# A change to a kernel

A Trainium2 kernel in raw Bass. Each change is traced through the code before it is run; then its result is given, and at the end why.

## The inputs

From the reference program:

~~~python
kernel_name = 'mk_decoder_postln_d4_seqx_r8_060aa7'
~~~

The reference program's inputs, by name, type and shape:

~~~text
x: float32 [32, 128, 128]
ctx_1024: float32 [32, 77, 128]
mask_SxS2_fk1: float32 [128, 77]
mask_BxSxS2_ik0: int32 [32, 128, 77]
L0_attn_Wq: float32 [128, 128]
L0_attn_Wk: float32 [128, 128]
L0_attn_Wv: float32 [128, 128]
L0_attn_Wo: float32 [128, 128]
L0_xattn_Wq1: float32 [8, 128, 16]
L0_xattn_Wk1: float32 [8, 128, 16]
L0_xattn_Wv1: float32 [8, 128, 16]
L0_xattn_Wo1: float32 [128, 128]
L0_xattn_Wq2: float32 [8, 128, 16]
L0_xattn_Wk2: float32 [8, 128, 16]
L0_xattn_Wv2: float32 [8, 128, 16]
L0_xattn_Wo2: float32 [128, 128]
L0_xattn_E1: float32 [64, 128]
L0_xattn_D1: float32 [128, 64]
L0_xattn_E2: float32 [64, 128]
L0_xattn_D2: float32 [128, 64]
L0_xattn_g1: float32 [128]
L0_xattn_b1: float32 [128]
L0_xattn_g2: float32 [128]
L0_xattn_b2: float32 [128]
L0_xattn_g3: float32 [128]
L0_xattn_b3: float32 [128]
L0_ffn_Wr: float32 [128, 32]
L0_ffn_br: float32 [32]
L0_ffn_Wg_s: float32 [128, 64]
L0_ffn_bg_s: float32 [64]
L0_ffn_Wu_s: float32 [128, 64]
L0_ffn_bu_s: float32 [64]
L0_ffn_Wd_s: float32 [64, 128]
L0_ffn_bd_s: float32 [128]
L0_ffn_Wg: float32 [32, 128, 64]
L0_ffn_bg: float32 [32, 64]
L0_ffn_Wu: float32 [32, 128, 64]
L0_ffn_bu: float32 [32, 64]
L0_ffn_Wd: float32 [32, 64, 128]
L0_ffn_bd: float32 [32, 128]
L1_attn_w_q: float32 [16, 128, 64]
L1_attn_w_k: float32 [16, 128, 64]
L1_attn_w_v: float32 [16, 128, 64]
L1_attn_w_o: float32 [1024, 128]
L1_xattn_Wq: float32 [128, 128]
L1_xattn_bq: float32 [128]
L1_xattn_Wk: float32 [128, 128]
L1_xattn_bk: float32 [128]
L1_xattn_Wv: float32 [128, 128]
L1_xattn_bv: float32 [128]
L1_xattn_Wo: float32 [128, 128]
L1_xattn_bo: float32 [128]
L1_ffn_w1_w: float32 [512, 128]
L1_ffn_w1_s: float32 [512]
L1_ffn_w2_w: float32 [512, 128]
L1_ffn_w2_s: float32 [512]
L1_ffn_h1_w: float32 [512, 512]
L1_ffn_h1_s: float32 [512]
L1_ffn_h2_w: float32 [512, 512]
L1_ffn_h2_s: float32 [512]
L1_ffn_w3_w: float32 [128, 512]
L1_ffn_w3_s: float32 [128]
L2_attn_Wq: float32 [128, 128]
L2_attn_bq: float32 [128]
L2_attn_Wk: float32 [128, 128]
L2_attn_bk: float32 [128]
L2_attn_Wv: float32 [128, 128]
L2_attn_bv: float32 [128]
L2_attn_Wp: float32 [128, 128]
L2_attn_bp: float32 [128]
L2_xattn_Wq: float32 [128, 128]
L2_xattn_bq: float32 [128]
L2_xattn_Wk: float32 [128, 128]
L2_xattn_bk: float32 [128]
L2_xattn_Wv: float32 [128, 128]
L2_xattn_bv: float32 [128]
L2_xattn_Wo: float32 [128, 128]
L2_xattn_bo: float32 [128]
L2_ffn_gate_W: float32 [8, 128]
L2_ffn_w1_e: float32 [8, 128, 512]
L2_ffn_w3_e: float32 [8, 128, 512]
L2_ffn_w2_e: float32 [8, 512, 128]
L2_ffn_w1_s: float32 [8, 128, 64]
L2_ffn_w3_s: float32 [8, 128, 64]
L2_ffn_w2_s: float32 [8, 64, 128]
L3_attn_Wq: float32 [128, 128]
L3_attn_bq: float32 [128]
L3_attn_Wk: float32 [128, 128]
L3_attn_bk: float32 [128]
L3_attn_Wv: float32 [128, 128]
L3_attn_bv: float32 [128]
L3_attn_Wo: float32 [128, 128]
L3_attn_bo: float32 [128]
L3_attn_rel_emb: float32 [511, 8]
L3_xattn_Wq: float32 [128, 128]
L3_xattn_Wk: float32 [128, 128]
L3_xattn_Wv: float32 [128, 128]
L3_xattn_Wo: float32 [128, 128]
L3_ffn_integration_weight: float32 [128]
L3_ffn_mu: float32 [128]
L3_ffn_router_w1: float32 [128, 32]
L3_ffn_router_b1: float32 [32]
L3_ffn_router_w2: float32 [32, 8]
L3_ffn_router_b2: float32 [8]
L3_ffn_halt_w1: float32 [128, 32]
L3_ffn_halt_b1: float32 [32]
L3_ffn_halt_w2: float32 [32, 1]
L3_ffn_halt_b2: float32 [1]
L3_ffn_expert_w1: float32 [8, 256, 64]
L3_ffn_expert_b1: float32 [8, 64]
L3_ffn_expert_w2: float32 [8, 64, 384]
L3_ffn_expert_b2: float32 [8, 384]
L3_ffn_shared_w1: float32 [256, 64]
L3_ffn_shared_b1: float32 [64]
L3_ffn_shared_w2: float32 [64, 384]
L3_ffn_shared_b2: float32 [384]
L3_ffn_shared_weight: float32 []
L3_ffn_refine_w1: float32 [128, 256]
L3_ffn_refine_b1: float32 [256]
L3_ffn_refine_w2: float32 [256, 128]
L3_ffn_refine_b2: float32 [128]
~~~

## The kernel

This version passes the check below. Parts that the changes do not touch are left out, as marked.

~~~python
from contextlib import ExitStack
import numpy as np
import concourse.bass as bass
from concourse import mybir
F32 = mybir.dt.float32
BF16 = mybir.dt.bfloat16
I32 = mybir.dt.int32
U32 = mybir.dt.uint32
ALU = mybir.AluOpType
ACT = mybir.ActivationFunctionType
AX = mybir.AxisListType
ENG = mybir.EngineType
P = 128
NB = 4
NG = 2
G = range(NG)
T = NB * P
KC = 77
EPS = 1e-5
L0A, L0X, L0F, L1A, L1X, L1F, L2A, L2X, L2F, L3A, L3X, L3F = range(12)
# ... lines 21 to 33 stand in the diff
    ctx = ExitStack()
    with ctx:
        def sb(name, shape, dt=F32):
            return ctx.enter_context(nc.sbuf_tensor(name, shape, dt))
        ps = ctx.enter_context(nc.psum_tensor("ps", [P, 8, T], F32))
        sems = []
        def signal(name, events):
            s = ctx.enter_context(nc.semaphore(name))
            sems.append(s)
            return Signal(s, events)
        def dma_sem(name):
            return ctx.enter_context(nc.semaphore(name))
        def pairs(keys, n=G):
            return [(k, i) for k in keys for i in n]
        x_tok = [sb(f"x_tok{g}", [P, NB, P]) for g in G]
        xT = [sb(f"xT{g}", [P, T]) for g in G]
        y_tok = [sb(f"y_tok{g}", [P, NB, P]) for g in G]
# ... lines 51 to 56 left out
        mask_i = sb("mask_i", [P, NG * NB, KC], I32)
        const = sb("const", [P, cols["const"]["_width"]])
# ... lines 59 to 67 stand in the diff
        arena = [sb(f"arena{k}", [P, ARENA[k]]) for k in range(2)]
        def w_loaded(L):
            s = w_even_loaded if L % 2 == 0 else w_odd_loaded
            return s.sem, 16 * s[L]
        def W(L, name, rows=P):
            o, r, c = cols[L][name]
            t = w_first[L] if L in (L0A, L0X) else (w_even if L % 2 == 0 else w_odd)
            return t[0:r, o:o + c]
        def C(name):
            o, r, c = cols["const"][name]
            return const[0:r, o:o + c]
        ident = C("ident")
        class Carve:
            def __init__(self, k, base=None, start=0):
                self.t, self.o = (arena[k] if base is None else base), start
            def take(self, n, rows=P):
                a = self.t[0:rows, self.o:self.o + n]
                self.o += n
                assert self.o <= self.t.shape[1], self.o
                return a
# ... lines 88 to 93 stand in the diff
        ctx_loaded = signal("ctx_loaded", [])
        stored = signal("result_stored", [])
# ... lines 96 to 105 left out
        def bank(k):
            return ps[:, k, :]
        def bcast(a, n):
            return a.rearrange("p (m o) -> p m o", o=1).to_broadcast([a.shape[0], a.shape[1], n])
# ... lines 110 to 117 left out
        def pe_hold(k, n):
            for _ in range(n):
                nc.tensor.matmul(bank(k), ones_bf[:, :], ones_bf[:, :].rearrange("p (r k) -> p r k", r=1)
                                 .to_broadcast([P, 4, P]), start=True, stop=True)
# ... lines 122 to 126 left out
        def dve_moments(dve, key, g):
# ... lines 128 to 134 left out
        def dve_normalise(dve, key, g, out):
            dve.wait_ge(rstd_ready.sem, rstd_ready[key, g])
            for b in range(NB):
                i = nc.vector.tensor_scalar(out[:, b, :], y_tok[g][:, b, :], mean_var[g][:, b, 0:1],
                                            rstd[g][:, b:b + 1], ALU.subtract, ALU.mult)
            i.then_inc(x_ready.sem, 1)
        def dve_sum(dve, key, g, residual=None, twice=False):
# ... lines 142 to 155 left out
        def dve_norm(dve, key, g, residual=None, twice=False):
            dve_sum(dve, key, g, residual, twice)
            dve_normalise(dve, key, g, y_tok[g] if key in ("x1", "x2", "x3") else x_tok[g])
# ... lines 159 to 203 left out
                nc.tensor.matmul(ps[:, j % 2, 0:P], C("causal"), a_f[j % 3][:, P:2 * P], start=True, stop=True)
                for k in range(2):
                    mm = nc.tensor.matmul(bank(2 + 2 * (j % 2) + k), C("causal"), a_kv[j % 2][:, k * T:(k + 1) * T],
                                          start=True, stop=True)
# ... lines 208 to 400 left out
            def hidden(g):
                pe.wait_ge(xT_ready.sem, xT_ready["x2", g])
                if g == 0:
                    pe.wait_ge(x_M_ready.sem, 1)
                nc.tensor.matmul(bank(4 + g), x_M[0], x_yT[g], start=True, stop=True).then_inc(x_hp.sem, 1)
            def down(g):
                pe.wait_ge(x_hs.sem, x_hs[g])
                for b in range(NB):
                    mm = nc.tensor.matmul(ps[:, 6 + g, b * P:(b + 1) * P], x_h[g][:, b * P:(b + 1) * P], x_M[1],
                                          start=True, stop=True)
                mm.then_inc(sub_ready.sem, 1)
# ... lines 412 to 482 left out
            dve.wait_ge(res_ready.sem, res_ready["x3", g])
# ... lines 484 to 581 left out
        def split3(src, dst):
# ... lines 583 to 591 left out
        def pe_turn_result(pe, key, g, copied, subT):
            pe.wait_ge(copied.sem, copied[g])
            for b in range(NB):
                mm = nc.tensor.transpose(ps[:, 6 + g, b * P:(b + 1) * P], subT[g][:, b * P:(b + 1) * P], ident)
            mm.then_inc(sub_ready.sem, 1)
# ... lines 597 to 607 left out
        f_bdf = c.take(P, 96)
# ... lines 609 to 626 stand in the diff
            pe_turn_state(pe, L0X, g)
            pe.wait_ge(xT_ready.sem, xT_ready[L0X, g])
# ... lines 629 to 631 left out
            mm.then_inc(f_route.sem, 1)
        def pe_l0f(pe):
            def turn_weights(g):
                pe.wait_ge(f_split.sem, f_split[g])
                for b in range(NB):
                    mm = nc.tensor.transpose(bank(4 + g)[0:96, 0:T // 2].bitcast(BF16)[:, b * P:(b + 1) * P],
                                             f_w3[g][:, b, :, :].rearrange("p s e -> p (s e)"), ident_bf[:, :])
                mm.then_inc(f_turn.sem, 1)
            def gate_up(g, p):
                i = FP.index((g, p))
                rows = P if p < 16 else 64
# ... lines 643 to 650 left out
            def down(g, p):
                i = FP.index((g, p))
                rows = P if p < 16 else 64
# ... lines 654 to 666 left out
            def spread(g, p):
                if p == 0:
                    pe.wait_ge(f_wc.sem, f_wc[g])
                i = FP.index((g, p))
                if p >= 1:
                    pe.wait_ge(f_wtd.sem, f_wtd[g, p - 1])
                nc.tensor.matmul(bank(4 + g), expand[:, p * P:(p + 1) * P], f_wT3[g], start=True, stop=True)\
                    .then_inc(f_sp.sem, 1)
            for i, (g, p) in enumerate(FP):
# ... lines 676 to 682 left out
                if i == NP + 2:
                    pe_turn_result(pe, L0F, 0, f_copied, f_sT)
# ... lines 685 to 693 stand in the diff
        def act_l0f_affinity(act):
            act_copy_state(act, L0X, 0, xT[0][:, :])
            act_affinity(act, 0)
        def act_l0f(act):
            def weights(g):
                act.wait_ge(f_turn.sem, f_turn[g])
                nc.scalar.activation(f_wT3[g], bank(4 + g)[0:96, 0:T // 2].bitcast(BF16), ACT.Copy)\
                    .then_inc(f_wc.sem, 1)
            for i, (g, p) in enumerate(FP):
                rows = P if p < 16 else 64
# ... lines 704 to 707 left out
                act.wait_ge(f_gu.sem, f_gu[g, p])
# ... lines 709 to 746 left out
        def dve_l0f(dve):
# ... lines 748 to 753 left out
            for i, (g, p) in enumerate(FP):
                rows = P if p < 16 else 64
# ... lines 756 to 938 left out
            def result(g):
                act.wait_ge(b_acc.sem, b_acc[8 * g + 7])
                nc.scalar.activation(b_sub_T[g], bank(6 + g), ACT.Copy).then_inc(b_copied.sem, 1)
# ... lines 942 to 1018 left out
        U = range(16)
# ... lines 1020 to 1098 left out
                mm = nc.tensor.transpose(ps[0:nk, 4 + h // 4, (h % 4) * P:(h % 4 + 1) * P], m["P"][u % 3][:, h, :],
                                         ident)
# ... lines 1101 to 1168 left out
            nc.gpsimd.tensor_tensor(m["P"][u % 3], m["P"][u % 3], bcast(m["sum"][u % 3], m["nk"]), ALU.mult)\
# ... lines 1170 to 1616 left out
                    mm = nc.tensor.matmul(bank(6 + g), W(L1F, "w3")[:, k * P:(k + 1) * P], g_h[g][:, k, :],
                                          start=(k == 0), stop=(k == 3))
# ... lines 1619 to 1643 left out
                nc.scalar.activation(g_sT[g], bank(6 + g), ACT.Identity, scale=W(L1F, "w3s")).then_inc(g_copied.sem, 1)
        def dve_l1f_scales(dve):
            dve.wait_ge(*w_loaded(L1F))
            nc.vector.tensor_scalar(g_s1h, W(L1F, "w1s"), 0.5, None, ALU.mult)
            nc.vector.drain()
            nc.vector.tensor_tensor(g_s12, g_s1h, W(L1F, "w2s"), ALU.mult)
# ... lines 1650 to 1756 left out
        def pool_l2a(pool):
            pool_context_zero(pool, L2X)
            for g in G:
# ... lines 1760 to 1765 stand in the diff
        e_idx = [c.take(NB * 8).bitcast(U32).rearrange("p (b e) -> p b e", b=NB) for g in G]
# ... lines 1767 to 1793 stand in the diff
            nc.vector.drain()
# ... lines 1795 to 1805 left out
        def pe_l2f_route(pe, g):
            if g == 0:
# ... lines 1808 to 1899 stand in the diff
            nc.vector.tensor_reduce(e_m[g], lgp, AX.X, ALU.max)
            nc.vector.drain()
            nc.vector.tensor_tensor(e_lg[g], lgp, bcast(e_m[g], 8), ALU.subtract).then_inc(e_sub.sem, 1)
        def dve_l2f_weights(dve, g):
            dve.wait_ge(e_exp.sem, e_exp[g])
# ... lines 1905 to 1907 left out
            nc.vector.drain()
# ... lines 1909 to 1956 stand in the diff
        r_mm = signal("r_position_terms", range(RB))
# ... lines 1958 to 1961 left out
        def pe_l3a(pe):
            pe.wait_ge(*w_loaded(L3A))
            for g in G:
# ... lines 1965 to 1967 left out
                pe.wait_ge(xT_ready.sem, xT_ready[L2F, g])
# ... lines 1969 to 2072 left out
            def spread(c):
                if c >= 2:
                    dve.wait_ge(r_mm.sem, r_mm[4 * (c - 2) + 3])
                q = R["q2"].rearrange("p (b t) -> p t b", b=NG * NB)[:, 16 * c:16 * c + 16, :]
                msk = C("head8").rearrange("p (t b h) -> p t b h", t=1, b=1).to_broadcast([P, 16, NG * NB, 16])
                nc.vector.tensor_tensor(R["Q"][c % 2], q.rearrange("p t (b o) -> p t b o", o=1)
                                        .to_broadcast([P, 16, NG * NB, 16]), msk, ALU.mult).then_inc(r_q.sem, 1)
# ... lines 2080 to 2214 left out
                pe.wait_ge(i_taken.sem, i_taken["hidden", s, 5])
# ... lines 2216 to 2247 left out
                    pe.wait_ge(i_taken.sem, i_taken["hidden", s, 4])
# ... lines 2249 to 2322 left out
            def take(item, out, rows=P, f=ACT.Copy, **kw):
                act.wait_ge(i_staged.sem, i_staged[item])
                nc.scalar.activation(out, bank(i_bank[item])[0:rows, :], f, **kw).then_inc(i_taken.sem, 1)
            def hidden(s):
                g, it = ST[s]
                for p in range(4):
                    take(("hidden", s, p), i_h[g][p], f=ACT.Gelu, bias=W(L3F, "eb1")[:, p:p + 1])
                take(("hidden", s, 4), i_sh[g][0:64, :], 64, f=ACT.Gelu, bias=W(L3F, "sb1", 64))
                take(("hidden", s, 5), i_hh[g], 32, f=ACT.Gelu, bias=W(L3F, "hb1", 32))
# ... lines 2332 to 2493 left out
                    dve.wait_ge(i_staged.sem, i_staged["spread", g, n])
                    nc.vector.tensor_copy(i_w[g][n] if n < 2 else i_mb[g][n - 2], bank(i_bank["spread", g, n]))\
# ... lines 2496 to 2521 left out
                            pool.wait_ge(i_taken.sem, i_taken["hidden", s, p])
# ... lines 2523 to 2559 left out
        with nc.Block() as block:
            @block.sync
            def _(sp):
                sp.dma_start(const[:, :], dram["const"]).then_inc(const_loaded, 16)
                sp.dma_start(arena[0][0:96, 0:32 * 64], dram["expand"]).then_inc(const_loaded, 16)
                sp.dma_start(arena[1][0:24, 0:8 * P], dram["expand8"]).then_inc(const_loaded, 16)
                for L in (L0A, L0X):
                    sp.dma_start(w_first[L][:, :], dram[f"w{L}"]).then_inc(w_first_loaded, 16)
                for g in G:
                    sp.dma_start(x_in[g][:, :, :], dram["x"][NB * g:NB * g + NB, :, :].rearrange("b t d -> t b d"))\
# ... lines 2570 to 2575 stand in the diff
                nc.vector.memset(ones_bf[:, :], 1.0)
                dve.wait_ge(const_loaded, 48)
# ... lines 2578 to 2583 stand in the diff
            with nc.Block() as block:
                @block.sync
                def _(sp):
# ... lines 2587 to 2591 left out
                    for g in G:
                        sp.wait_ge(sub_read.sem, sub_read[L0A, g])
                        sp.dma_start(x_in[g][:, :, :],
# ... lines 2595 to 2600 stand in the diff
                                sp.wait_ge(res_ready.sem, res_ready[L - 2, 1])
                        t = w_even if L % 2 == 0 else w_odd
                        sp.dma_start(t[:, 0:cols[L]["_width"]], dram[f"w{L}"]).then_inc(w_loaded(L)[0], 16)
                    for g in G:
                        sp.wait_ge(x_ready.sem, x_ready[L3F, g])
                        sp.dma_start(out[bass.ds(NG * NB * step + NB * g, NB), :, :].rearrange("b t d -> t b d"),
                                     x_tok[g][:, :, :]).then_inc(stored.sem, 16)
                    sp.wait_ge(x_loaded.sem, 16 * NG)
                    sp.wait_ge(stored.sem, 16 * NG)
                @block.tensor
                def _(pe):
                    for layer in pe_layers:
                        layer(pe)
                @block.scalar
                def _(act):
                    for layer in act_layers:
                        layer(act)
                @block.vector
                def _(dve):
                    for layer in dve_layers:
                        layer(dve)
                @block.gpsimd
                def _(pool):
                    for layer in pool_layers:
                        layer(pool)
            nc.multi_engine_barrier([ENG.PE, ENG.DVE, ENG.Activation, ENG.Pool, ENG.SP],
                                    sems_to_clear=range(sems[0].num, sems[-1].num + 1))
def arrange(inp):
    f = {k: np.asarray(v) for k, v in inp.items()}
    packs = {}
    def T_(n):
        return f[n].T
    def col(a):
        return a.reshape(-1, 1)
    def rows(a, n=P):
        return np.broadcast_to(a.reshape(1, -1), (n, a.size))
    def heads(n):
        return f[n].transpose(1, 0, 2).reshape(P, -1)
    def spread(n):
        w = f[n].T.reshape(8, 4, 4, P).transpose(1, 0, 2, 3)
        return np.broadcast_to(w[:, None], (4, 4, 8, 4, P)).reshape(P, 4 * P)
    eye = np.eye(P, dtype=np.float32)
    p = np.arange(P)
    packs["const"] = [
# ... lines 2645 to 2650 left out
        ("head8", (p[:, None] // 8 == np.arange(16)[None, :]).astype(np.float32)),
        ("early", np.where(np.arange(16)[None, :] <= p[:, None], 0.0, -1e30).astype(np.float32)),
# ... lines 2653 to 2658 stand in the diff
                ("Wo", T_("L0_attn_Wo"))]
    packs[1] = [
        ("qkv0", np.concatenate([heads("L0_xattn_Wq1"), heads("L0_xattn_Wk1"), heads("L0_xattn_Wv1")], 1)),
        ("qkv1", np.concatenate([heads("L0_xattn_Wq2"), heads("L0_xattn_Wk2"), heads("L0_xattn_Wv2")], 1)),
        ("Wo0", spread("L0_xattn_Wo1")), ("Wo1", spread("L0_xattn_Wo2")),
        ("E1", f["L0_xattn_E1"]), ("D1", T_("L0_xattn_D1")), ("E2", f["L0_xattn_E2"]), ("D2", T_("L0_xattn_D2")),
        *[(f"{v}{k}", rows(f[f"L0_xattn_{v}{k}"])) for k in (1, 2, 3) for v in "gb"],
        *[(f"{v}{k}c", col(f[f"L0_xattn_{v}{k}"])) for k in (1, 2) for v in "gb"],
    ]
    def experts(n):
        return f[n].transpose(1, 0, 2).reshape(P, -1)
    packs[2] = [
        ("Wr", f["L0_ffn_Wr"]), ("br", rows(f["L0_ffn_br"])),
        ("Wg", experts("L0_ffn_Wg")), ("Wu", experts("L0_ffn_Wu")),
        ("Wd", f["L0_ffn_Wd"].reshape(16, P, P).transpose(1, 0, 2).reshape(P, -1)),
        ("Wgs", f["L0_ffn_Wg_s"]), ("Wus", f["L0_ffn_Wu_s"]), ("Wds", f["L0_ffn_Wd_s"]),
        ("bg", f["L0_ffn_bg"].reshape(16, P).T), ("bu", f["L0_ffn_bu"].reshape(16, P).T),
# ... lines 2676 to 2678 left out
    packs[3] = [("Wq", experts("L1_attn_w_q")), ("Wk", experts("L1_attn_w_k")), ("Wv", experts("L1_attn_w_v")),
                ("Wo", f["L1_attn_w_o"].reshape(8, P, P).transpose(1, 0, 2).reshape(P, -1))]
    packs[4] = [(w, T_(f"L1_xattn_{w}")) for w in ("Wq", "Wk", "Wv", "Wo")] + \
# ... lines 2682 to 2687 left out
    packs[5] = [("w1", chunks("L1_ffn_w1_w")), ("w2", chunks("L1_ffn_w2_w")), ("h1", chunks("L1_ffn_h1_w")),
                ("h2", chunks("L1_ffn_h2_w")), ("w3", chunks("L1_ffn_w3_w")),
                *[(f"{n}s", scale(f"L1_ffn_{n}_s")) for n in ("w1", "w2", "h1", "h2", "w3")]]
    packs[6] = [("Wq", f["L2_attn_Wq"]), ("Wkv", np.concatenate([f["L2_attn_Wk"], f["L2_attn_Wv"]], 1)),
                ("Wo", f["L2_attn_Wp"]), ("bq", col(f["L2_attn_bq"])),
                ("bkv", np.concatenate([rows(f["L2_attn_bk"]), rows(f["L2_attn_bv"])], 1)),
                ("bo", rows(f["L2_attn_bp"]))]
    packs[7] = [(w, f[f"L2_xattn_{w}"]) for w in ("Wq", "Wk", "Wv", "Wo")] + \
               [(b, col(f[f"L2_xattn_{b}"])) for b in ("bq", "bk", "bv")] + \
               [("bo", rows(f["L2_xattn_bo"])), ("mask", f["mask_SxS2_fk1"])]
# ... lines 2698 to 2705 stand in the diff
               [("bo", rows(f["L3_attn_bo"])), ("rel", np.concatenate([f["L3_attn_rel_emb"].T] * 16, 0))]
    packs[10] = [(w, T_(f"L3_xattn_{w}")) for w in ("Wq", "Wk", "Wv", "Wo")]
# ... lines 2708 to 2710 left out
    packs[11] = [
        ("iw", col(f["L3_ffn_integration_weight"])), ("mu", col(f["L3_ffn_mu"])),
        ("rw1", f["L3_ffn_router_w1"]), ("rb1", col(f["L3_ffn_router_b1"])),
        ("rw2", f["L3_ffn_router_w2"]), ("rb2", rows(f["L3_ffn_router_b2"])),
        ("hw1", f["L3_ffn_halt_w1"]), ("hb1", col(f["L3_ffn_halt_b1"])),
        ("hw2", np.broadcast_to(f["L3_ffn_halt_w2"], (32, P))), ("hb2", rows(f["L3_ffn_halt_b2"])),
# ... lines 2717 to 2725 left out
    arrays, cols = {}, {}
    for key, items in packs.items():
        at, where, parts = 0, {}, []
# ... lines 2729 to 2734 left out
        cols[key] = where
        arrays["const" if key == "const" else f"w{key}"] = np.ascontiguousarray(np.concatenate(parts, 1))
    arrays["x"] = np.concatenate([f["x"], np.zeros((NG * NB, P, P), np.float32)], 0)
    arrays["ctxT"] = np.ascontiguousarray(f["ctx_1024"].transpose(2, 0, 1).reshape(P, -1))
# ... lines 2739 to 2744 stand in the diff
    import concourse.bacc as bacc
    from concourse.bass_utils import run_bass_kernel_spmd
    arrays, cols = arrange(inputs)
    n = inputs["x"].shape[0]
    nc = bacc.Bacc("TRN2", target_bir_lowering=False, num_devices=1)
    dram = {k: nc.dram_tensor("in_" + k, a.shape, mybir.dt.from_np(a.dtype), kind="ExternalInput").ap()
            for k, a in arrays.items()}
    out = nc.dram_tensor("result", (n, P, P), F32, kind="ExternalOutput").ap()
# ... lines 2753 to 2755 left out
~~~

## The check

Each version is built for the chip and then run in the instruction-level simulator with its race detector on. The run must end, and the outputs must be finite and agree with the reference within bounds. A version can fail by a data race, a semaphore race, a deadlock, NaN or inf, wrong values, a read of memory that it has not written, or a refusal by the build. The simulator fills memory that was never written with NaN and refuses most reads of bytes that still belong to an earlier tile.

## Change 1, to the kernel above

~~~diff
--- before.py
+++ after.py
@@ -21,13 +21,15 @@
 LN_KEYS = [L0A, "x1", "x2", "x3", L0X, L0F, L1A, L1X, L1F, L2A, L2X, L2F, L3A, L3X, L3F]
 NORMS = ([(L0A, 0), (L0A, 1), ("x1", 0), ("x1", 1), ("x2", 0), ("x3", 0), ("x2", 1), (L0X, 0), ("x3", 1), (L0X, 1)]
          + [(k, g) for k in LN_KEYS[5:] for g in G])
-SUBS = [n for n in NORMS if n[0] != L0X]
+SUBS = [n for n in NORMS if n[0] not in (L0X, L2F)]
 TURNS = ([(k, g) for k in ("in", L0A, "x1") for g in range(NG)] + [("x2", 0), ("x2", 1), (L0X, 0), (L0X, 1)]
          + [(k, g) for k in LN_KEYS[5:] if k != L3F for g in range(NG)])
 class Signal:
-    def __init__(self, sem, events):
+    def __init__(self, sem, events, first=0):
         self.sem = sem
-        self.value = {e: n + 1 for n, e in enumerate(events)}
+        self.value = {e: first + n + 1 for n, e in enumerate(events)}
+    def then(self, events):
+        return Signal(self.sem, events, len(self.value))
     def __getitem__(self, event):
         return self.value[event]
 def build(nc, dram, cols, out, steps):
@@ -59,9 +61,10 @@
         expand = sb("expand", [96, 32 * 64], BF16)
         expand8 = sb("expand8", [24, 8 * P], BF16)
         ident_bf = sb("ident_bf", [P, P], BF16)
+        causal_bf = sb("causal_bf", [P, P], BF16)
         ones_bf = sb("ones_bf", [P, P], BF16)
         w_first = [sb(f"w_{L}", [P, cols[L]["_width"]]) for L in (L0A, L0X)]
-        w_even = sb("w_even", [P, max(cols[L]["_width"] for L in range(2, 12, 2))])
+        w_even = sb("w_even", [P, 13832])
         w_odd = sb("w_odd", [P, max(cols[L]["_width"] for L in range(3, 12, 2))])
         x_in = [sb(f"x_in{g}", [P, NB, P]) for g in G]
         ARENA = [9216, 11600]
@@ -88,6 +91,8 @@
         w_first_loaded = dma_sem("first_weights_loaded")
         const_loaded = dma_sem("const_loaded")
         first_x_loaded = dma_sem("first_x_loaded")
+        zeroed = dma_sem("zeroed")
+        rows_cleared = dma_sem("rows_cleared")
         w_even_loaded = signal("even_layer_weights_loaded", range(2, 12, 2))
         w_odd_loaded = signal("odd_layer_weights_loaded", range(3, 12, 2))
         x_loaded = signal("x_loaded", [])
@@ -609,18 +614,18 @@
         f_bd3 = c.take(3 * P // 2, 96).bitcast(BF16).rearrange("p (s d) -> p s d", s=3)
         NP = 17
         FP = [(g, p) for g in G for p in range(NP)]
-        f_route = signal("f_logits", list(G))
-        f_bias = signal("f_logits_biased", list(G))
-        f_tanh = signal("f_tanh", list(G))
-        f_split = signal("f_weights_split", list(G))
-        f_turn = signal("f_weights_turned", list(G))
-        f_wc = signal("f_weights_copied", list(G))
-        f_gu = signal("f_gate_up", FP)
-        f_silu = signal("f_silu", FP)
-        f_hid = signal("f_up_done", FP)
-        f_wtd = signal("f_hidden_weighted", FP)
-        f_down = signal("f_down", FP)
-        f_copied = signal("f_result_copied", list(G))
+        f_route = signal("expert_logits", list(G))
+        f_bias = signal("expert_logits_shifted", list(G))
+        f_tanh = signal("expert_affinities", list(G))
+        f_split = signal("expert_weights_chosen", list(G))
+        f_turn = signal("expert_weights_turned_or_ranked", list(G))
+        f_wc = signal("expert_weights_copied_or_placed", list(G))
+        f_gu = signal("expert_gate_up", FP)
+        f_silu = signal("expert_silu", FP)
+        f_hid = signal("expert_up_done", FP)
+        f_wtd = signal("expert_input_weighted_or_copied", FP)
+        f_down = signal("expert_down", FP)
+        f_copied = signal("expert_result_copied_or_shared_read", list(G))
         def pe_l0f_route(pe, g):
             if g == 0:
                 pe.wait_ge(*w_loaded(L0F))
@@ -685,9 +690,9 @@
             down(*FP[-1])
             pe_turn_result(pe, L0F, 1, f_copied, f_sT)
             nc.tensor.drain().then_inc(layer_done.sem, 1)
-        f_sp = signal("f_weights_spread", [(g, p) for g in G for p in range(16)])
+        f_sp = signal("expert_weights_spread_or_rows_turned", [(g, p) for g in G for p in range(16)])
         f_bd = signal("f_bias_split", [0])
-        f_acc = signal("f_result", list(G))
+        f_acc = signal("expert_result", list(G))
         def act_affinity(act, g):
             act.wait_ge(f_bias.sem, f_bias[g])
             nc.scalar.activation(f_rep[g], f_lg[g], ACT.Tanh, scale=0.5).then_inc(f_tanh.sem, 1)
@@ -1760,6 +1765,7 @@
                 pool_add_bias(pool, L2A, L1F, g, W(L2A, "bo"))
             for g in G:
                 pool_rstd(pool, L2A, g)
+        ET = 15
         c = Carve(0)
         e_lg = [c.take(NB * 8).rearrange("p (b e) -> p b e", b=NB) for g in G]
         e_top = [c.take(NB * 8).rearrange("p (b e) -> p b e", b=NB) for g in G]
@@ -1767,27 +1773,51 @@
         e_idf = [c.take(NB * 8).rearrange("p (b e) -> p b e", b=NB) for g in G]
         e_sel = [c.take(NB * 16).rearrange("p (s b e) -> p s b e", s=2, b=NB) for g in G]
         e_m = [c.take(NB) for g in G]
-        e_w3 = [c.take(NB * 12).bitcast(BF16).rearrange("p (b s e) -> p b s e", b=NB, s=3) for g in G]
-        e_wT3 = [c.take(T // 2, 24).bitcast(BF16) for g in G]
-        e_xw = [c.take(T) for _ in range(2)]
+        e_M = [c.take(NB * 4).bitcast(BF16).rearrange("p (b e) -> p b e", b=NB) for g in G]
+        e_full = c.take(32)
+        e_bef = c.take(8 * 32)
+        e_base = c.take(8)
+        e_at = c.take(NB * 8).rearrange("p (b e) -> p b e", b=NB)
+        e_pick = c.take(2 * NB * 8)
+        e_row = c.take(2 * NB)
+        e_past = c.take(ET * 7)
+        e_own = c.take(ET)
+        e_slot = [c.take(2 * NB).bitcast(I32) for g in G]
+        e_w_row = [c.take(ET).bitcast(I32) for g in G]
+        e_w_col = [c.take(ET).bitcast(I32) for g in G]
+        e_xT = [c.take(T) for _ in range(2)]
         e_sg = [c.take(T) for _ in range(2)]
         e_h = [c.take(T) for _ in range(2)]
-        e_sT = [c.take(T) for g in G]
-        EC = [(g, n) for g in G for n in range(36)]
-        EX = [(g, e) for g in G for e in range(8)]
-        e_route = signal("e_logits", list(G))
-        e_sub = signal("e_logits_less_max", list(G))
-        e_exp = signal("e_exp", list(G))
-        e_split = signal("e_weights_split", list(G))
-        e_turn = signal("e_weights_turned", list(G))
-        e_wc = signal("e_weights_copied", list(G))
-        e_sp = signal("e_weights_spread", EX)
-        e_xs = signal("e_state_weighted", EX)
-        e_gu = signal("e_gate_up", EC)
-        e_silu = signal("e_silu", EC)
-        e_hid = signal("e_hidden", EC)
-        e_down = signal("e_down", EC)
-        e_copied = signal("e_result_copied", list(G))
+        e_o = [c.take(T).rearrange("p (n d) -> p n d", n=4) for _ in range(4)]
+        e_y = [c.take(2 * T).rearrange("p (s b d) -> p s b d", s=2, b=NB) for g in G]
+        c = Carve(0, w_even, cols[L2F]["_width"])
+        e_wx = [c.take(8 * P) for _ in range(4)]
+        e_xs = [c.take(ET * P).rearrange("p (n d) -> p n d", n=ET) for g in G]
+        e_sorted = [nc.dram_tensor(f"sorted_rows{g}", (ET * P, P), F32, kind="Internal").ap() for g in G]
+        e_result = [nc.dram_tensor(f"expert_rows{g}", (ET * P, P), F32, kind="Internal").ap() for g in G]
+        EI = [("s", g, m) for g in G for m in range(4)] + [("t", g, n) for g in G for n in range(ET)]
+        EB = [(g, q) for g in G for q in range(4)]
+        e_route = f_route.then(list(G))
+        e_sub = f_bias.then(list(G))
+        e_exp = f_tanh.then(list(G))
+        e_msk = f_split.then(list(G))
+        e_rank = f_turn.then(list(G))
+        e_pos = f_wc.then(list(G))
+        e_gu = f_gu.then(EI)
+        e_silu = f_silu.then(EI)
+        e_hid = f_hid.then(EI)
+        e_down = f_down.then(EI)
+        e_sr = f_copied.then(list(G))
+        e_tp = f_sp.then(EB)
+        e_tc = f_wtd.then(EB)
+        e_oc = f_acc.then(EB)
+        e_sent = signal("e_rows_sent", [])
+        e_loaded = [signal(f"e_rows_loaded{q}", []) for q in range(4)]
+        e_weights = [signal(f"e_expert_weights{k}", []) for k in range(4)]
+        e_stored = signal("e_expert_rows_stored", [])
+        e_back = signal("e_expert_rows_back", [])
+        def e_tiles(q):
+            return range(4 * q, min(4 * q + 4, ET))
         def top_two(lg, top, idx, idf, sel):
             for b in range(NB):
                 nc.vector.max(top[:, b, :], lg[:, b, :])
@@ -1808,92 +1838,131 @@
                 pe.wait_ge(*w_loaded(L2F))
             pe_turn_state(pe, L2X, g)
             pe.wait_ge(xT_ready.sem, xT_ready[L2X, g])
-            if g:
-                pe.wait_ge(e_xs.sem, e_xs[0, 0])
             for b in range(NB):
                 mm = nc.tensor.matmul(ps[:, 6 - g, 8 * b:8 * b + 8], xT[g][:, b * P:(b + 1) * P], W(L2F, "gate"),
                                       start=True, stop=True)
             mm.then_inc(e_route.sem, 1)
         def pe_l2f(pe):
-            def turn_weights(g):
-                pe.wait_ge(e_split.sem, e_split[g])
+            def ranks(g):
+                pe.wait_ge(e_msk.sem, e_msk[g])
+                o = ps[:, 4 + g, :]
+                nc.tensor.matmul(o[:, 0:32], causal_bf[:, :], e_M[g].rearrange("p b e -> p (b e)"),
+                                 start=True, stop=False, skip_group_check=True)
+                for b in range(NB - 1):
+                    n = NB - 1 - b
+                    nc.tensor.matmul(o[:, 8 * b + 8:32], ones_bf[:, :], e_M[g][:, b:b + 1, :].to_broadcast([P, n, 8]),
+                                     start=False, stop=False, skip_group_check=True)
                 for b in range(NB):
-                    mm = nc.tensor.transpose(bank(5)[0:24, 0:T // 2].bitcast(BF16)[:, b * P:(b + 1) * P],
-                                             e_w3[g][:, b, :, :].rearrange("p s e -> p (s e)"), ident_bf[:, :])
-                mm.then_inc(e_turn.sem, 1)
-            def spread(g, e):
-                if e == 0:
-                    pe.wait_ge(e_wc.sem, e_wc[g])
-                if (g, e) > (0, 0):
-                    pe.wait_ge(e_xs.sem, e_xs[g, e] - 1)
-                nc.tensor.matmul(bank(4), expand8[:, e * P:(e + 1) * P], e_wT3[g], start=True, stop=True)\
-                    .then_inc(e_sp.sem, 1)
+                    mm = nc.tensor.matmul(o[:, 32:40], ones_bf[:, :], e_M[g][:, b, :],
+                                          start=False, stop=(b == NB - 1), skip_group_check=True)
+                mm.then_inc(e_rank.sem, 1)
+            def turn_rows(g, q):
+                if (g, q) > (0, 0):
+                    pe.wait_ge(e_tc.sem, e_tc[g, q] - 1)
+                pe.wait_ge(e_loaded[q].sem, 16 * (g + 1))
+                for n in e_tiles(q):
+                    mm = nc.tensor.transpose(ps[:, 4, (n % 4) * P:(n % 4 + 1) * P], e_xs[g][:, n, :], ident)
+                mm.then_inc(e_tp.sem, 1)
             def gate_up(i):
-                g, n = EC[i]
+                kind, g, n = EI[i]
                 if i >= 2:
-                    pe.wait_ge(e_hid.sem, i - 1)
-                if n < 32:
-                    w1, w3 = W(L2F, "w1")[:, n * P:(n + 1) * P], W(L2F, "w3")[:, n * P:(n + 1) * P]
-                    x3 = e_xw[(n // 4) % 2]
-                    if n % 4 == 0:
-                        pe.wait_ge(e_xs.sem, e_xs[g, n // 4])
-                else:
-                    m = n - 32
-                    w1, w3 = W(L2F, "w1s")[:, m * P:(m + 1) * P], W(L2F, "w3s")[:, m * P:(m + 1) * P]
-                    x3 = xT[g][:, :]
-                nc.tensor.matmul(bank(i % 2), w1, xT[g][:, :], start=True, stop=True)
-                nc.tensor.matmul(bank(2 + i % 2), w3, x3, start=True, stop=True).then_inc(e_gu.sem, 1)
+                    pe.wait_ge(e_hid.sem, e_hid[EI[i - 2]])
+                if kind == "s":
+                    nc.tensor.matmul(bank(i % 2), W(L2F, "w1s")[:, n * P:(n + 1) * P], xT[g][:, :], start=True, stop=True)
+                    nc.tensor.matmul(bank(2 + i % 2), W(L2F, "w3s")[:, n * P:(n + 1) * P], xT[g][:, :],
+                                     start=True, stop=True).then_inc(e_gu.sem, 1)
+                    return
+                q, m = divmod(ET * g + n, 4)
+                if n % 4 == 0:
+                    pe.wait_ge(e_tc.sem, e_tc[g, n // 4])
+                pe.wait_ge(e_weights[m].sem, 16 * (q + 1))
+                x = e_xT[(n // 4) % 2][:, (n % 4) * P:(n % 4 + 1) * P]
+                for k in range(2):
+                    for c in range(4):
+                        mm = nc.tensor.matmul(ps[:, 2 * k + i % 2, c * P:(c + 1) * P],
+                                              e_wx[m][:, k * T + c * P:k * T + (c + 1) * P], x, start=True, stop=True)
+                mm.then_inc(e_gu.sem, 1)
             def down(i):
-                g, n = EC[i]
-                pe.wait_ge(e_hid.sem, i + 1)
-                w = W(L2F, "w2")[:, n * P:(n + 1) * P] if n < 32 else W(L2F, "w2s")[:, (n - 32) * P:(n - 31) * P]
-                nc.tensor.matmul(bank(6 + g), w, e_h[i % 2], start=(n == 0), stop=(n == 35)).then_inc(e_down.sem, 1)
-            pe_hold(2, 10)
-            turn_weights(0)
-            pe_hold(2, 2)
-            spread(0, 0)
-            for i, (g, n) in enumerate(EC):
+                kind, g, n = EI[i]
+                if kind == "s":
+                    pe.wait_ge(e_hid.sem, e_hid[EI[i]])
+                    for b in range(NB):
+                        mm = nc.tensor.matmul(ps[:, 6 + g, b * P:(b + 1) * P], e_h[i % 2][:, b * P:(b + 1) * P],
+                                              W(L2F, "w2s")[:, n * P:(n + 1) * P], start=(n == 0 and b == 0),
+                                              stop=(n == 3), skip_group_check=True)
+                    mm.then_inc(e_down.sem, 1)
+                    return
+                if n == 0:
+                    pe.wait_ge(e_pos.sem, e_pos[g])
+                col = pe.value_load(e_w_col[g][0:1, n:n + 1], min_val=0, max_val=7 * T)
+                q = n // 4
+                if n % 4 == 0:
+                    if (g, q) in ((0, 0), (0, 1)):
+                        pe.wait_ge(e_sr.sem, e_sr[q])
+                    else:
+                        pe.wait_ge(e_oc.sem, e_oc[g, q] - 2)
+                pe.wait_ge(e_hid.sem, e_hid[EI[i]])
+                for c in range(4):
+                    mm = nc.tensor.matmul(ps[:, 6 + q % 2, (n % 4) * P:(n % 4 + 1) * P], e_h[i % 2][:, c * P:(c + 1) * P],
+                                          W(L2F, "w2")[:, bass.ds(col + c * P, P)], start=(c == 0), stop=(c == 3))
+                mm.then_inc(e_down.sem, 1)
+            for i, (kind, g, n) in enumerate(EI):
+                if (kind, g, n) == ("t", 0, 0):
+                    turn_rows(0, 0)
                 gate_up(i)
                 if i >= 1:
                     down(i - 1)
-                if n < 32 and n % 4 == 1 and n // 4 + 1 < 8:
-                    spread(g, n // 4 + 1)
-                if i == 8:
+                if i == 1:
+                    ranks(0)
+                if i == 3:
                     pe_l2f_route(pe, 1)
-                if i == 30:
-                    turn_weights(1)
-                if i == 34:
-                    spread(1, 0)
-                if i == 39:
-                    pe_turn_result(pe, L2F, 0, e_copied, e_sT)
-            down(len(EC) - 1)
-            pe_turn_result(pe, L2F, 1, e_copied, e_sT)
+                if i == 9:
+                    ranks(1)
+                if kind == "t" and n % 4 == 1 and (g, n // 4) < (1, 3):
+                    turn_rows(*EB[EB.index((g, n // 4)) + 1])
+            down(len(EI) - 1)
+            for q in (2, 3):
+                pe.wait_ge(e_oc.sem, e_oc[1, q])
             nc.tensor.drain().then_inc(layer_done.sem, 1)
         def act_l2f_exps(act, g):
             act.wait_ge(e_sub.sem, e_sub[g])
             nc.scalar.activation(e_lg[g], e_lg[g], ACT.Exp).then_inc(e_exp.sem, 1)
         def act_l2f(act):
-            def weights(g):
-                act.wait_ge(e_turn.sem, e_turn[g])
-                nc.scalar.activation(e_wT3[g], bank(5)[0:24, 0:T // 2].bitcast(BF16), ACT.Copy).then_inc(e_wc.sem, 1)
-            def result(g):
-                act.wait_ge(e_down.sem, e_down[g, 35])
-                nc.scalar.activation(e_sT[g], bank(6 + g), ACT.Copy).then_inc(e_copied.sem, 1)
-            weights(0)
-            for i, (g, n) in enumerate(EC):
-                if i == 9:
+            def copy_rows(g, q):
+                act.wait_ge(e_tp.sem, e_tp[g, q])
+                if (g, q) >= (0, 2):
+                    g2, q2 = EB[EB.index((g, q)) - 2]
+                    act.wait_ge(e_gu.sem, e_gu["t", g2, e_tiles(q2)[-1]])
+                w = P * len(e_tiles(q))
+                nc.scalar.activation(e_xT[q % 2][:, 0:w], ps[:, 4, 0:w], ACT.Copy).then_inc(e_tc.sem, 1)
+            def result(g, q):
+                act.wait_ge(e_down.sem, e_down["t", g, e_tiles(q)[-1]])
+                if g:
+                    act.wait_ge(e_stored.sem, 16 * 4)
+                w = len(e_tiles(q))
+                nc.scalar.activation(e_o[q][:, 0:w, :], ps[:, 6 + q % 2, 0:w * P].rearrange("p (n d) -> p n d", n=w),
+                                     ACT.Copy).then_inc(e_oc.sem, 1)
+                act.wait_ge(e_oc.sem, e_oc[g, q])
+                act.dma_start(e_result[g][4 * q * P:(4 * q + w) * P, :].rearrange("(n p) d -> p n d", p=P),
+                              e_o[q][:, 0:w, :]).then_inc(e_stored.sem, 16)
+            for i, (kind, g, n) in enumerate(EI):
+                if i == 4:
                     act_copy_state(act, L2X, 1, xT[1][:, :])
-                if i == 14:
+                if i == 5:
                     act_l2f_exps(act, 1)
-                if i == 32:
-                    weights(1)
-                act.wait_ge(e_gu.sem, e_gu[g, n])
+                if (kind, g, n) == ("t", 0, 0):
+                    copy_rows(0, 0)
+                if i >= 2 and EI[i - 2][0] == "t":
+                    _, g2, n2 = EI[i - 2]
+                    if n2 == e_tiles(n2 // 4)[-1]:
+                        result(g2, n2 // 4)
+                act.wait_ge(e_gu.sem, e_gu[kind, g, n])
                 if i >= 2:
-                    act.wait_ge(e_hid.sem, i - 1)
+                    act.wait_ge(e_hid.sem, e_hid[EI[i - 2]])
                 nc.scalar.activation(e_sg[i % 2], bank(i % 2), ACT.Silu).then_inc(e_silu.sem, 1)
-                if i == 37:
-                    result(0)
-            result(1)
+                if kind == "t" and n % 4 == 1 and (g, n // 4) < (1, 3):
+                    copy_rows(*EB[EB.index((g, n // 4)) + 1])
+            result(1, 3)
         def dve_l2f_less_max(dve, g):
             dve.wait_ge(e_route.sem, e_route[g])
             lgp = ps[:, 6 - g, 0:32].rearrange("p (b e) -> p b e", b=NB)
@@ -1909,48 +1978,131 @@
             nc.vector.tensor_tensor(e_lg[g], e_lg[g], bcast(e_m[g], 8), ALU.mult)
             nc.vector.drain()
             top_two(e_lg[g], e_top[g], e_idx[g], e_idf[g], e_sel[g])
-            nc.vector.tensor_tensor(e_sel[g][:, 0, :, :], e_sel[g][:, 0, :, :], e_sel[g][:, 1, :, :], ALU.add)
-            nc.vector.drain()
-            nc.vector.scalar_tensor_tensor(out=e_lg[g], in0=e_lg[g], scalar=0.5, in1=e_sel[g][:, 0, :, :],
-                                           op0=ALU.mult, op1=ALU.mult)
-            nc.vector.drain()
-            split3(e_lg[g], e_w3[g]).then_inc(e_split.sem, 1)
+            nc.vector.tensor_tensor(e_M[g], e_sel[g][:, 0, :, :], e_sel[g][:, 1, :, :], ALU.add).then_inc(e_msk.sem, 1)
+            nc.vector.tensor_scalar(e_top[g], e_top[g], 0.5, None, ALU.mult)
         def dve_l2f(dve):
-            def weighted(g, e):
-                dve.wait_ge(e_sp.sem, e_sp[g, e])
-                if (g, e) >= (0, 2):
-                    k = EX.index((g, e)) - 2
-                    g2, e2 = EX[k]
-                    dve.wait_ge(e_gu.sem, e_gu[g2, 4 * e2 + 3])
-                nc.vector.tensor_tensor(e_xw[e % 2], bank(4), xT[g][:, :], ALU.mult).then_inc(e_xs.sem, 1)
-            weighted(0, 0)
-            dve_normalise(dve, L2X, 1, x_tok[1])
-            for i, (g, n) in enumerate(EC):
-                if i == 12:
-                    dve_l2f_less_max(dve, 1)
-                if i == 18:
-                    dve_l2f_weights(dve, 1)
-                dve.wait_ge(e_silu.sem, e_silu[g, n])
+            def place(g):
+                dve.wait_ge(e_rank.sem, e_rank[g])
+                rank = ps[:, 4 + g, 0:32].rearrange("p (b e) -> p b e", b=NB)
+                full = e_full.rearrange("p (e k) -> p e k", k=4)
+                nc.vector.tensor_tensor(full, bcast(ps[:, 4 + g, 32:40], 4), C("over").rearrange("p (o k) -> p o k", o=1)
+                                        .to_broadcast([P, 8, 4]), ALU.is_gt)
+                nc.vector.drain()
+                bef = e_bef.rearrange("p (e k) -> p e k", e=8)
+                nc.vector.tensor_tensor(bef, e_full.rearrange("p (o k) -> p o k", o=1).to_broadcast([P, 8, 32]),
+                                        C("before").rearrange("p (e k) -> p e k", e=8), ALU.mult)
+                nc.vector.drain()
+                nc.vector.tensor_reduce(e_base, bef, AX.X, ALU.add)
+                nc.vector.drain()
+                nc.vector.tensor_tensor(e_at, rank, e_base.rearrange("p (o e) -> p o e", o=1).to_broadcast([P, NB, 8]),
+                                        ALU.add)
+                nc.vector.tensor_tensor(e_past.rearrange("p (n e) -> p n e", n=ET), bcast(C("starts"), 7),
+                                        e_base[:, 1:8].rearrange("p (o e) -> p o e", o=1).to_broadcast([P, ET, 7]), ALU.is_ge)
+                nc.vector.drain()
+                pick = e_pick.rearrange("p (s m) -> p s m", s=2)
+                nc.vector.tensor_tensor(pick, e_sel[g].rearrange("p s b e -> p s (b e)"),
+                                        e_at.rearrange("p b e -> p (b e)").rearrange("p (o m) -> p o m", o=1)
+                                        .to_broadcast([P, 2, NB * 8]), ALU.mult)
+                nc.vector.tensor_reduce(e_own, e_past.rearrange("p (n e) -> p n e", n=ET), AX.X, ALU.add)
+                nc.vector.drain()
+                nc.vector.tensor_reduce(e_row, e_pick.rearrange("p (m e) -> p m e", e=8), AX.X, ALU.add)
+                nc.vector.tensor_scalar(e_w_row[g], e_own, float(P), None, ALU.mult)
+                nc.vector.tensor_scalar(e_w_col[g], e_own, float(T), None, ALU.mult)
+                nc.vector.drain()
+                nc.vector.tensor_scalar(e_slot[g], e_row, -1.0, None, ALU.add).then_inc(e_pos.sem, 1)
+            def hidden(i):
+                kind, g, n = EI[i]
+                dve.wait_ge(e_silu.sem, e_silu[kind, g, n])
                 if i >= 2:
-                    dve.wait_ge(e_down.sem, i - 1)
-                if n < 32:
+                    dve.wait_ge(e_down.sem, e_down[EI[i - 2]])
+                if kind == "t":
                     j = nc.vector.tensor_tensor(e_h[i % 2], bank(2 + i % 2), e_sg[i % 2], ALU.mult)
                 else:
                     j = nc.vector.scalar_tensor_tensor(out=e_h[i % 2], in0=bank(2 + i % 2), scalar=0.0625,
                                                        in1=e_sg[i % 2], op0=ALU.mult, op1=ALU.mult)
                 j.then_inc(e_hid.sem, 1)
-                if n < 32 and n % 4 == 1 and n // 4 + 1 < 8:
-                    weighted(g, n // 4 + 1)
-                if i == 34:
-                    weighted(1, 0)
-                if i == 40:
-                    dve_sum(dve, L2F, 0)
-                if i == 41:
+            def shared_sum(g):
+                dve.wait_ge(e_down.sem, e_down["s", g, 3])
+                nc.vector.tensor_tensor(y_tok[g][:, :, :].rearrange("p b d -> p (b d)"), bank(6 + g),
+                                        x_tok[g][:, :, :].rearrange("p b d -> p (b d)"), ALU.add).then_inc(e_sr.sem, 1)
+            def combine(g):
+                dve.wait_ge(e_back.sem, 16 * 2 * NB * (g + 1))
+                for k in range(2):
+                    nc.vector.drain()
+                    for b in range(NB):
+                        nc.vector.scalar_tensor_tensor(out=y_tok[g][:, b, :], in0=e_y[g][:, k, b, :],
+                                                       scalar=e_top[g][:, b, k:k + 1], in1=y_tok[g][:, b, :],
+                                                       op0=ALU.mult, op1=ALU.add)
+                dve_moments(dve, L2F, g)
+            for i, (kind, g, n) in enumerate(EI):
+                hidden(i)
+                if i == 0:
+                    dve_normalise(dve, L2X, 1, x_tok[1])
+                    place(0)
+                if i == 4:
+                    shared_sum(0)
+                    dve_l2f_less_max(dve, 1)
+                if i == 6:
+                    dve_l2f_weights(dve, 1)
+                if i == 8:
+                    shared_sum(1)
+                if i == 10:
+                    place(1)
+                if (kind, g, n) == ("t", 1, 7):
+                    combine(0)
+                if (kind, g, n) == ("t", 1, 9):
                     dve_normalise(dve, L2F, 0, x_tok[0])
-            dve_norm(dve, L2F, 1)
+            combine(1)
+            dve_normalise(dve, L2F, 1, x_tok[1])
         def pool_l2f(pool):
-            for g in G:
+            def send(g):
+                pool.wait_ge(e_pos.sem, e_pos[g])
+                if g:
+                    pool.wait_ge(e_sent.sem, 16 * 2 * NB)
+                for k in range(2):
+                    for b in range(NB):
+                        nc.gpsimd.indirect_dma_start(
+                            e_sorted[g], bass.IndirectOffsetOnAxis(e_slot[g][:, NB * k + b:NB * k + b + 1], 0),
+                            x_tok[g][:, b, :], None).then_inc(e_sent.sem, 16)
+            def fetch(g):
+                pool.wait_ge(e_stored.sem, 16 * 4 * (g + 1))
+                if g:
+                    pool.wait_ge(e_back.sem, 16 * 2 * NB)
+                for k in range(2):
+                    for b in range(NB):
+                        nc.gpsimd.indirect_dma_start(
+                            e_y[g][:, k, b, :], None, e_result[g],
+                            bass.IndirectOffsetOnAxis(e_slot[g][:, NB * k + b:NB * k + b + 1], 0))\
+                            .then_inc(e_back.sem, 16)
+            send(0)
+            send(1)
+            for g in G:
+                fetch(g)
                 pool_rstd(pool, L2F, g)
+        def sp_l2f(sp):
+            def weights(g, n):
+                q, m = divmod(ET * g + n, 4)
+                row = sp.value_load(e_w_row[g][0:1, n:n + 1], min_val=0, max_val=7 * P)
+                if ET * g + n >= 4:
+                    sp.wait_ge(e_gu.sem, e_gu["t", g, n] - 4)
+                sp.dma_start(e_wx[m], dram["w8x"][bass.ds(row, P), :]).then_inc(e_weights[m].sem, 16)
+            def rows(g):
+                sp.wait_ge(e_sent.sem, 16 * 2 * NB * (g + 1))
+                for q in range(4):
+                    if g:
+                        sp.wait_ge(e_loaded[q].sem, 16)
+                    n = e_tiles(q)
+                    sp.dma_start(e_xs[g][:, n[0]:n[-1] + 1, :],
+                                 e_sorted[g][n[0] * P:(n[-1] + 1) * P, :].rearrange("(n p) d -> p n d", p=P))\
+                        .then_inc(e_loaded[q].sem, 16)
+            for g in G:
+                sp.wait_ge(e_pos.sem, e_pos[g])
+                for n in range(ET):
+                    weights(g, n)
+                    if (g, n) == (0, 3):
+                        rows(0)
+                    if (g, n) == (0, 12):
+                        rows(1)
         R = CB[L3A]
         RB = 32
         r_q = signal("r_queries_spread", range(8))
@@ -2570,6 +2722,14 @@
                         .then_inc(first_x_loaded, 16)
                 sp.wait_ge(w_first_loaded, 32)
                 sp.wait_ge(first_x_loaded, 16 * NG)
+                sp.wait_ge(zeroed, 1)
+                for g in G:
+                    sp.dma_start(e_sorted[g].rearrange("(n p) d -> p n d", p=P),
+                                 arena[0][:, 4096:4096 + ET * P].rearrange("p (n d) -> p n d", n=ET)).then_inc(rows_cleared, 16)
+                sp.wait_ge(rows_cleared, 32)
+            @block.gpsimd
+            def _(pool):
+                nc.gpsimd.memset(arena[0][:, 4096:4096 + ET * P], 0.0).then_inc(zeroed, 1)
             @block.vector
             def _(dve):
                 nc.vector.memset(minus_half[:, :], -0.5)
@@ -2578,6 +2738,7 @@
                 nc.vector.tensor_copy(expand[:, :], arena[0][0:96, 0:32 * 64])
                 nc.vector.tensor_copy(expand8[:, :], arena[1][0:24, 0:8 * P])
                 nc.vector.tensor_copy(ident_bf[:, :], ident)
+                nc.vector.tensor_copy(causal_bf[:, :], C("causal"))
                 nc.vector.drain()
         nc.all_engine_barrier()
         with nc.Fori(0, steps) as step:
@@ -2595,6 +2756,8 @@
                                      dram["x"][bass.ds(NG * NB * step + NG * NB + NB * g, NB), :, :]
                                      .rearrange("b t d -> t b d")).then_inc(x_loaded.sem, 16)
                     for L in range(2, 12):
+                        if L == L3X:
+                            sp_l2f(sp)
                         if L >= 4:
                             sp.wait_ge(layer_done.sem, layer_done[L - 2])
                             if (L - 2, 1) in res_ready.value:
@@ -2653,6 +2816,10 @@
         ("ones_r", np.broadcast_to(np.arange(32)[None, None, :] // 8 == np.arange(4)[None, :, None],
                                    (P, 4, 32)).reshape(P, 4 * 32).astype(np.float32)),
         ("mrow", ((p[:, None] % 32 < 12) & (p[:, None] % 4 == np.arange(4)[None, :])).astype(np.float32)),
+        ("over", np.broadcast_to(128.0 * np.arange(4, dtype=np.float32)[None, :], (P, 4))),
+        ("before", np.broadcast_to(np.where(np.arange(32)[None, :] // 4 < np.arange(8)[:, None], 128.0, 0.0)
+                                   .reshape(1, -1), (P, 256)).astype(np.float32)),
+        ("starts", np.broadcast_to(128.0 * np.arange(15, dtype=np.float32)[None, :], (P, 15))),
         ("iota8", np.broadcast_to(np.arange(8, dtype=np.float32)[None, :], (P, 8))),
     ]
     packs[0] = [("Wqkv", np.concatenate([T_("L0_attn_Wq"), T_("L0_attn_Wk"), T_("L0_attn_Wv")], 1)),
@@ -2698,8 +2865,7 @@
     def down(n):
         w = f[n]
         return w.reshape(-1, P, P).transpose(1, 0, 2).reshape(P, -1)
-    packs[8] = [("gate", T_("L2_ffn_gate_W")), ("w1", experts("L2_ffn_w1_e")), ("w3", experts("L2_ffn_w3_e")),
-                ("w2", down("L2_ffn_w2_e")), ("w1s", experts("L2_ffn_w1_s")), ("w3s", experts("L2_ffn_w3_s")),
+    packs[8] = [("gate", T_("L2_ffn_gate_W")), ("w2", down("L2_ffn_w2_e")), ("w1s", experts("L2_ffn_w1_s")), ("w3s", experts("L2_ffn_w3_s")),
                 ("w2s", down("L2_ffn_w2_s"))]
     packs[9] = [(w, T_(f"L3_attn_{w}")) for w in ("Wq", "Wk", "Wv", "Wo")] + \
                [(b, col(f[f"L3_attn_{b}"])) for b in ("bq", "bk", "bv")] + \
@@ -2739,6 +2905,7 @@
     arrays["mask_b"] = f["mask_BxSxS2_ik0"]
     e = np.arange(96) % 32
     arrays["expand"] = (e[:, None] == (np.arange(2048) // 64)[None, :]).astype(np.float32)
+    arrays["w8x"] = np.ascontiguousarray(np.concatenate([f["L2_ffn_w1_e"], f["L2_ffn_w3_e"]], 2).reshape(8 * P, 8 * P))
     arrays["expand8"] = ((np.arange(24) % 8)[:, None] == (np.arange(1024) // P)[None, :]).astype(np.float32)
     return arrays, cols
 def kernel(**inputs):
~~~

### Trace

1. Hunks in order.
- `SUBS` drops L2F; `Signal.then` continues an old semaphore's counts.
- `causal_bf`, `w_even` fixed at 13832, semaphores `zeroed` and `rows_cleared`.
- L0F signals renamed. L2F buffers re-carved in arena 0 and the `w_even` tail; four DRAM row tensors added.
- PE L2F: `ranks` (banks 4, 5), `turn_rows` (bank 4), shared and tile `gate_up` (banks 0-3), `down` (banks 6, 7).
- ACT: `copy_rows`, `result` with a store. DVE: `place`, `shared_sum`, `combine`. Pool: `send`, `fetch`. SP: `sp_l2f`.
- Prologue zeroes the sorted rows. Constants `over`, `before`, `starts`; `w8x`; pack 8 loses w1 and w3.

2. Space. L2F width is 8 + 4096 + 3·512 = 5640. The tail takes 4·1024 + 2·1920 = 7936, total 13576, within 13832. The old pack was 8 + 3·4096 + 1536 = 13832. Arena 0: small buffers through `e_w_col` sum to 1020, then xT/sg/h 3072, `e_o` 2048, `e_y` 2048, total 8188 of 9216. New SBUF is 275 fp32 of constants plus 256 bytes of `causal_bf`. The full SBUF total cannot be formed.

3. Tile count. 512 tokens with two experts each give 1024 rows; eight experts pad to at most 8 + 7 = 15 tiles. `over` gives count > 0, 128, 256, 384, so ceil(count/128). `before` sums 128 times the tiles of lower experts. `starts >= base[1..7]` sums to an expert in 0..7. The slot is base + inclusive rank - 1, at most 1919. Row ≤ 896 and column ≤ 3584; the last slice ends at 3584 + 384 + 128 = 4096, exactly w2's width.

4. `ranks` in PSUM: can the partly covered first write spoil columns 32:40? The first matmul has start=True and clears the bank's bits; columns 32:40 then overwrite on their first touch and add on the next three. For b=0, n=3, output 8:32 is 24 columns and the moving operand 3·8. For b=2, 8 columns. The Trainium skill's PSUM page gives exactly this rule for groups on disjoint columns. The shared `down` uses it too: start only at n=0, b=0, and the other b slices overwrite where bits are clear. Expert groups run their four c steps without another group opening.

5. Bank 4: `turn_rows(0,0)` overwrites ranks that `place(0)` reads. It waits `e_loaded[0]`; SP issued that after `e_sent` 128; Pool sent after `e_pos[0]`, the last DVE op of `place(0)`. Later turns wait `e_tc - 1`, the previous copy. Bank 5: route logits for g=1 are read by `less_max(1)` before `e_msk[1]`, which `ranks(1)` awaits. The removed `e_xs[0,0]` wait was on a signal of the spreads, which no longer exist. The bank of `pe_turn_state` is in omitted lines.

6. Banks 6 and 7. Tile (0,0) waits `e_sr[0]`, tile group (0,1) waits `e_sr[1]`; `shared_sum` reads banks 6 and 7 respectively. Group (0,2) waits the count of (0,0); (1,0) is index 4 and waits index 2, which is (0,2), also bank 6. At the end PE waits both last `e_oc`. Logits g=0 in bank 6 are read by DVE before `hidden(0)`, which `down(0)` awaits.

7. First trips, deadlock. PE: gate_up(0), gate_up(1), down(0), ranks(0). DVE: hidden(0), normalise, place(0) awaiting ranks(0), which needs only `e_msk[0]` and hid(0). PE i=3 turns state 1; ACT copies at its i=4 after silu(3), which needs hid(1), reached after place(0). DVE i=4: shared_sum(0) needs down(3), issued after gate_up(4), which needs hid(2) and xT[1]. ACT i=5 exps need less_max(1). DVE i=6 weights, then ranks(1) at PE i=9 and place(1) after hidden(10). No cycle.

8. SP order. Weights 0..3, then rows(0) at `e_sent` 128; weights(0,12) waits gu of tile 8; rows(1) waits 256, met after place(1), which needs hidden(10), i.e. tile (0,2). PE needs row group (1,0) at tile (0,13), later. The slot wait `e_gu - 4` names tile k-4 and `e_weights` is awaited at 16·(q+1); tile 29 is q=7, m=1, value 128. `sp_l2f` stands before the L3X load and after the L3A load, whose wait is on L2X.

9. `e_xT` reuse. Copy (0,2) waits gu of (0,3), the last reader of `e_xT[0]`; copy (1,0) waits gu of (0,11). Transposes trail: n=13 calls (1,0) and, in g=1, is excluded. Closed.

10. ACT results. Tile (0,3) completes before result at tile (0,5). Result (0,3) occurs at (1,1), result (1,2) at (1,13), and (1,3) after the loop. Each waits `e_oc` before its own DMA reads `e_o`. g=1 results wait `e_stored` 64, all four earlier stores, so no partial sum of two groups can satisfy `fetch(0)`'s 64. `fetch(1)` needs 128.

11. Return path. `combine(0)` at (1,7) waits `e_back` 128, fed by the store issued at ACT's (1,1). Pool passes send(1) first, whose need ended at place(1). `fetch(1)` sits behind `pool_rstd(0)`, fed by `combine(0)`. normalise at (1,9) follows. No cycle. Overwriting x_tok[0] there is after send's completion, chained through `e_sent`, rows, stores and back.

12. Same-engine DVE order. In `place` each dependent pair has a drain; `e_past` and `e_at` both follow the one after `e_base`. `combine` drains before each k. Whether `dve_moments` opens with a drain, after the last y_tok write, is in omitted lines.

13. Values. `e_row` is (s, b), matching `NB*k+b`. The weight 0.5·p moves from the up input to the expert output, which is linear. w8x's row e·128+d and columns k·512+c·128 match `e_wx`. Padding rows of `e_sorted` are zeroed in the prologue (4096..6016, clear of expand's 0..2048) after `zeroed`; all 15 result tiles are written. Later steps leave finite old rows there, never fetched.

14. Reused semaphores. Counts start at len(value): `e_tp` at 32, `e_tc` at 34, `e_oc` at 2. They hold if L0F emits every event; some emitters are omitted, but the lists match 34 pairs and 32 spreads. All new DMA totals (256 sent, 32 per `e_loaded`, 128 stored, 256 back) have a full wait before the clear, as do those of the `e_weights` semaphores. `SUBS` loses L2F, as do `pe_turn_result` and `dve_sum`.

15. Operands. GpSimd touches no PSUM; VectorE takes one PSUM input per op; rank operands are bf16 holding 0 and 1, exact. Indirect DMA is on Pool, and destination rows are unique.

16. No fault follows from the printed lines. The riskiest access is PE overwriting bank 4 after `place(0)`, closed by `pe.wait_ge(e_loaded[q].sem, 16 * (g + 1))`. Remaining risk lies in omitted helpers and arena neighbours. A pass is forecast.

Verdict before the run: it passes the check (chance of passing: 77 in 100).

### Result

The version failed with a semaphore race.

~~~text
SemaphoreRace: Pool (I-11709) drains, which waits for semaphore $223 e_rows_sent to reach 512, the software DGE's count for the DMAs it queued on it, but the semaphore is at 256 after being decremented or cleared without a dma_reset: on hardware Pool is still waiting (dma_reset the semaphore before clearing it).
~~~

## Trying a fix

The message says that Pool's drain wants `e_rows_sent` at 512 while the semaphore stands at 256. `send` issues 2·NB = 8 indirect DMAs per group, each adding 16, so both groups add 256 per step. `sems_to_clear` returns the semaphore to zero between steps, but the software DGE's own count goes on: after the second step it is 512 against 256. Step 14 checked only the waits before the clear. The change set this off by putting Pool DMAs on cleared signals. `e_back` adds the same 256 in `fetch` and has the same slip. The repair must reset the DGE's counts with `dma_reset` before each clear, when no engine still uses the counts. The end of the loop body, over the cleared range, serves both.

~~~diff
--- before.py
+++ after.py
@@ -2787,4 +2787,6 @@
                     for layer in pool_layers:
                         layer(pool)
+            nc.all_engine_barrier()
+            nc.gpsimd.dma_reset(range(sems[0].num, sems[-1].num + 1))
             nc.multi_engine_barrier([ENG.PE, ENG.DVE, ENG.Activation, ENG.Pool, ENG.SP],
                                     sems_to_clear=range(sems[0].num, sems[-1].num + 1))
~~~

Every engine reaches the first barrier after its waits, and Pool resets the counts there. The second barrier clears the semaphores only after Pool arrives, so the next step starts with both counts at zero and its drain asks for 256. No space and no signal is added. The risks are the argument form that `dma_reset` takes, since no printed line calls it, and a second-step fault that this stop hid. Both weigh moderately against a pass. Chance of passing: 77 in 100.

The patched version passed the check.

With the barrier and the reset in place the check reports no race, on `e_back` either; the patched version was not run on a chip. The patch cures the fault and keeps the whole change. The new `nc.all_engine_barrier()` holds Pool's reset until every engine has reached the end of the trip; its need is not proven.

## Why change 1 failed

The deciding rule comes from the message: a semaphore that the software DGE counts for queued DMAs needs a `dma_reset` before it is cleared, when Pool queues more DMAs on it and drains afterwards, as in the next trip here. The Trainium skill's page "DMA: Bandwidth & Descriptors" adds that DMAs issued from GpSimd are the software DGE's.

Before the change, the printed DMAs were issued from `sp`, so the clear touched no such count in the printed lines.

By the message, Pool would still be waiting on a chip. That is the simulator's statement, and it was not run on a chip.

The trace in hindsight. Step 14 stopped short at totals and waits that hold: "All new DMA totals (256 sent, 32 per `e_loaded`, 128 stored, 256 back) have a full wait before the clear." The totals are right, and SP's `rows(1)` and DVE's `combine(1)` do wait for 256. The gap is in what the step took from them: it assumed that a full wait makes any DMA semaphore safe to clear, and treated Pool-issued DMAs like those of SP and ACT.

The printed code showed the difference: `nc.gpsimd.indirect_dma_start` increments semaphores in the cleared range, the loop repeats, and no `dma_reset` stands in the printed lines of the failing version. That the reset is required came only with the message.

Step 15 noted "Indirect DMA is on Pool" but checked only legality and unique rows. Steps 7 and 11 looked for deadlock within one trip and did not follow the loop's clear. Step 16 was therefore wrong that "No fault follows from the printed lines" and that the remaining risk lay in omitted code.

To carry over. When a change adds DMAs issued from GpSimd, check whether any semaphore they increment is later cleared or decremented, as at the end of a loop's trip, and look for a full wait and a `dma_reset` before that. A wait for the total does not reset the software DGE's count.
